# Top-k threshold search with precomputed next candidates, unchained mask comparisons, and interleaved low-part splits of the scan state

A Trainium2 kernel in raw Bass, reviewed for correctness before it was run.

## The reference

~~~python
import numpy as np
import jax
import jax.numpy as jnp
def _softmax(x, axis=-1):
    return jax.nn.softmax(x, axis=axis)
def _gelu(x):
    return jax.nn.gelu(x, approximate=True)
def _silu(x):
    return jax.nn.silu(x)
def _sigmoid(x):
    return jax.nn.sigmoid(x)
def _layernorm(x, axis=-1, eps=1e-05):
    m = jnp.mean(x, axis=axis, keepdims=True)
    v = jnp.var(x, axis=axis, keepdims=True)
    return (x - m) / jnp.sqrt(v + eps)
def _scatter_add(tgt, idx, src, axis=0):
    return tgt.at[idx].add(src)
def _segment_sum(src, seg, n):
    return jax.ops.segment_sum(src, seg, n)
kernel_name = 'mk_decoder_postln_d1_seqx_r4_52bafe'
def setup_inputs(seed: int=0):
    np.random.seed(seed)
    _w = jnp.asarray
    def _rec_inputs():
        import jax
        import jax.numpy as jnp
        _rk = jax.random.key(seed)
        x = -0.0002928 + 1 * jax.random.normal(jax.random.fold_in(_rk, 1), (2, 1024, 256), jnp.float32)
        _lenS = 1024 - jax.random.randint(jax.random.fold_in(_rk, 7), (2,), 0, max(1, 1024 // 4) + 1, jnp.int32)
        _lenS2 = 64 - jax.random.randint(jax.random.fold_in(_rk, 8), (2,), 0, max(1, 64 // 4) + 1, jnp.int32)
        _ctx_1024P = jax.random.normal(jax.random.fold_in(_rk, 11), (2, 16, 256), jnp.float32)
        _ctx_1024c = jax.random.dirichlet(jax.random.fold_in(_rk, 511), 0.3 * jnp.ones((16,), jnp.float32), (2, 64))
        _ctx_1024t = jnp.einsum('bsk,bkd->bsd', _ctx_1024c, _ctx_1024P)
        _ctx_1024t = _ctx_1024t * jax.lax.rsqrt(jnp.mean(jnp.square(_ctx_1024t)) + 1e-12) * 0.953939
        ctx_1024 = 4.13588e-05 + 0.999923 * (_ctx_1024t + 0.3 * jax.random.normal(jax.random.fold_in(_rk, 611), (2, 64, 256), jnp.float32))
        return (x, ctx_1024)
    x, ctx_1024 = _rec_inputs()
    def _L0_attn_setup():
        import jax, jax.numpy as jnp
        import numpy as np
        B, T, D_MODEL, D_STATE = (8, 512, 256, 64)
        key = jax.random.key(seed)
        ks = jax.random.split(key, 10)
        def lecun(k, shape):
            fan_in = shape[0]
            return jax.random.normal(k, shape, dtype=jnp.float32) / jnp.sqrt(jnp.float32(fan_in))
        return {'x': jax.random.normal(ks[0], (B, T, D_MODEL), dtype=jnp.float32), 'W_in': lecun(ks[1], (D_MODEL, D_STATE)), 'b_in': jnp.zeros((D_STATE,), dtype=jnp.float32), 'W_gate': lecun(ks[2], (D_MODEL, D_MODEL)), 'b_gate': jnp.zeros((D_MODEL,), dtype=jnp.float32), 'W_out': lecun(ks[3], (D_MODEL, D_MODEL)), 'b_out': jnp.zeros((D_MODEL,), dtype=jnp.float32), 'A': lecun(ks[4], (D_STATE, D_STATE)) * 0.1, 'Bm': lecun(ks[5], (D_STATE, D_STATE)), 'C': lecun(ks[6], (D_MODEL, D_STATE)), 'D': lecun(ks[7], (D_MODEL, D_STATE))}
    _L0_attn_all = _L0_attn_setup()
    _L0_attn_in = {k: v for k, v in _L0_attn_all.items() if k in ('W_in', 'b_in', 'W_gate', 'b_gate', 'W_out', 'b_out', 'A', 'Bm', 'C', 'D')}
    del _L0_attn_all
    def _L0_xattn_setup():
        import jax, jax.numpy as jnp
        import numpy as np
        import math
        EMBED_DIM = 256
        NUM_HEADS = 16
        D_K = EMBED_DIM // NUM_HEADS
        B, S_DEC, S_ENC = (4, 256, 512)
        key = jax.random.key(seed)
        ks = jax.random.split(key, 12)
        s = 1.0 / math.sqrt(EMBED_DIM)
        return {'Q_decoder': jax.random.normal(ks[0], (B, S_DEC, EMBED_DIM), jnp.float32), 'K_encoder': jax.random.normal(ks[1], (B, S_ENC, EMBED_DIM), jnp.float32), 'V_encoder': jax.random.normal(ks[2], (B, S_ENC, EMBED_DIM), jnp.float32), 'Wq': jax.random.normal(ks[3], (EMBED_DIM, EMBED_DIM), jnp.float32) * s, 'bq': jnp.zeros((EMBED_DIM,), jnp.float32), 'Wk': jax.random.normal(ks[4], (EMBED_DIM, EMBED_DIM), jnp.float32) * s, 'bk': jnp.zeros((EMBED_DIM,), jnp.float32), 'Wv': jax.random.normal(ks[5], (EMBED_DIM, EMBED_DIM), jnp.float32) * s, 'bv': jnp.zeros((EMBED_DIM,), jnp.float32), 'Wo': jax.random.normal(ks[6], (EMBED_DIM, EMBED_DIM), jnp.float32) * s, 'bo': jnp.zeros((EMBED_DIM,), jnp.float32)}
    _L0_xattn_all = _L0_xattn_setup()
    _L0_xattn_in = {k: v for k, v in _L0_xattn_all.items() if k in ('Wq', 'bq', 'Wk', 'bk', 'Wv', 'bv', 'Wo', 'bo')}
    del _L0_xattn_all
    def _L0_ffn_setup():
        import jax, jax.numpy as jnp
        import numpy as np
        B, S, H = (4, 512, 256)
        E = 8
        GS = 2
        NG = E // GS
        F = int(H * 4 * (2.0 / 3.0))
        key = jax.random.key(seed)
        ks = jax.random.split(key, 7)
        sc_h = 1.0 / np.sqrt(H)
        sc_f = 1.0 / np.sqrt(F)
        return {'x': jax.random.normal(ks[0], (B, S, H), dtype=jnp.float32), 'Wr': jax.random.normal(ks[1], (H, E), dtype=jnp.float32) * sc_h, 'br': jnp.zeros((E,), dtype=jnp.float32), 'W_up': jax.random.normal(ks[2], (NG, H, F), dtype=jnp.float32) * sc_h, 'b_up': jax.random.normal(ks[3], (NG, F), dtype=jnp.float32) * 0.01, 'W_down': jax.random.normal(ks[4], (E, F, H), dtype=jnp.float32) * sc_f, 'b_down': jax.random.normal(ks[5], (E, H), dtype=jnp.float32) * 0.01}
    _L0_ffn_all = _L0_ffn_setup()
    _L0_ffn_in = {k: v for k, v in _L0_ffn_all.items() if k in ('Wr', 'br', 'W_up', 'b_up', 'W_down', 'b_down')}
    del _L0_ffn_all
    return {'x': x, 'ctx_1024': ctx_1024, 'L0_attn_W_in': _L0_attn_in['W_in'], 'L0_attn_b_in': _L0_attn_in['b_in'], 'L0_attn_W_gate': _L0_attn_in['W_gate'], 'L0_attn_b_gate': _L0_attn_in['b_gate'], 'L0_attn_W_out': _L0_attn_in['W_out'], 'L0_attn_b_out': _L0_attn_in['b_out'], 'L0_attn_A': _L0_attn_in['A'], 'L0_attn_Bm': _L0_attn_in['Bm'], 'L0_attn_C': _L0_attn_in['C'], 'L0_attn_D': _L0_attn_in['D'], 'L0_xattn_Wq': _L0_xattn_in['Wq'], 'L0_xattn_bq': _L0_xattn_in['bq'], 'L0_xattn_Wk': _L0_xattn_in['Wk'], 'L0_xattn_bk': _L0_xattn_in['bk'], 'L0_xattn_Wv': _L0_xattn_in['Wv'], 'L0_xattn_bv': _L0_xattn_in['bv'], 'L0_xattn_Wo': _L0_xattn_in['Wo'], 'L0_xattn_bo': _L0_xattn_in['bo'], 'L0_ffn_Wr': _L0_ffn_in['Wr'], 'L0_ffn_br': _L0_ffn_in['br'], 'L0_ffn_W_up': _L0_ffn_in['W_up'], 'L0_ffn_b_up': _L0_ffn_in['b_up'], 'L0_ffn_W_down': _L0_ffn_in['W_down'], 'L0_ffn_b_down': _L0_ffn_in['b_down']}
def reference(x, ctx_1024, L0_attn_W_in, L0_attn_b_in, L0_attn_W_gate, L0_attn_b_gate, L0_attn_W_out, L0_attn_b_out, L0_attn_A, L0_attn_Bm, L0_attn_C, L0_attn_D, L0_xattn_Wq, L0_xattn_bq, L0_xattn_Wk, L0_xattn_bk, L0_xattn_Wv, L0_xattn_bv, L0_xattn_Wo, L0_xattn_bo, L0_ffn_Wr, L0_ffn_br, L0_ffn_W_up, L0_ffn_b_up, L0_ffn_W_down, L0_ffn_b_down):
    import jax
    import jax.numpy as jnp
    def _L0_attn_ref(x, W_in, b_in, W_gate, b_gate, W_out, b_out, A, Bm, C, D):
        import jax, jax.numpy as jnp
        import numpy as np
        B, T, D_MODEL, D_STATE = (8, 512, 256, 64)
        u = x @ W_in + b_in
        gate = jax.nn.sigmoid(x @ W_gate + b_gate)
        u_t_first = jnp.swapaxes(u, 0, 1)
        h0 = jnp.zeros((x.shape[0], A.shape[0]), dtype=x.dtype)
        def step(h, u_t):
            h = h @ A + u_t @ Bm
            return (h, h)
        _, hs = jax.lax.scan(step, h0, u_t_first)
        hs = jnp.swapaxes(hs, 0, 1)
        y = jnp.einsum('btn,dn->btd', hs, C) + jnp.einsum('btn,dn->btd', u, D)
        y = y * gate
        return y @ W_out + b_out
    def _L0_xattn_ref(Q_decoder, K_encoder, V_encoder, Wq, bq, Wk, bk, Wv, bv, Wo, bo):
        import jax, jax.numpy as jnp
        import numpy as np
        import math
        EMBED_DIM = 256
        NUM_HEADS = 16
        D_K = EMBED_DIM // NUM_HEADS
        B, S_DEC, S_ENC = (4, 256, 512)
        b, sd, d = Q_decoder.shape
        se = K_encoder.shape[1]
        Q = (Q_decoder @ Wq + bq).reshape(b, sd, NUM_HEADS, D_K).transpose(0, 2, 1, 3)
        K = (K_encoder @ Wk + bk).reshape(b, se, NUM_HEADS, D_K).transpose(0, 2, 1, 3)
        V = (V_encoder @ Wv + bv).reshape(b, se, NUM_HEADS, D_K).transpose(0, 2, 1, 3)
        scores = jnp.einsum('bhqd,bhkd->bhqk', Q, K) / math.sqrt(D_K)
        attn = jax.nn.softmax(scores, axis=-1)
        out = jnp.einsum('bhqk,bhkd->bhqd', attn, V)
        out = out.transpose(0, 2, 1, 3).reshape(b, sd, d)
        return out @ Wo + bo
    def _L0_ffn_ref(x, Wr, br, W_up, b_up, W_down, b_down):
        import jax, jax.numpy as jnp
        import numpy as np
        B, S, H = (4, 512, 256)
        E = 8
        GS = 2
        NG = E // GS
        F = int(H * 4 * (2.0 / 3.0))
        b, s, h = x.shape
        n_tok = b * s
        k = n_tok // E
        xf = x.reshape(n_tok, h)
        logits = xf @ Wr + br
        Sm = jax.nn.softmax(logits, axis=-1)
        G_t, idx_t = jax.lax.top_k(Sm.T, k)
        G = G_t.T
        idx = idx_t.T
        tokens = xf[idx]
        group = jnp.arange(E) // GS
        Wu = W_up[group]
        bu = b_up[group]
        mid = jax.nn.silu(jnp.einsum('keh,ehf->kef', tokens, Wu) + bu)
        out = jnp.einsum('kef,efh->keh', mid, W_down) + b_down
        y = jnp.zeros_like(xf).at[idx].add(G[..., None] * out)
        return y.reshape(b, s, h)
    x = _layernorm(x + _L0_attn_ref(x, L0_attn_W_in, L0_attn_b_in, L0_attn_W_gate, L0_attn_b_gate, L0_attn_W_out, L0_attn_b_out, L0_attn_A, L0_attn_Bm, L0_attn_C, L0_attn_D), axis=-1)
    x = _layernorm(x + _L0_xattn_ref(x, ctx_1024, ctx_1024, L0_xattn_Wq, L0_xattn_bq, L0_xattn_Wk, L0_xattn_bk, L0_xattn_Wv, L0_xattn_bv, L0_xattn_Wo, L0_xattn_bo), axis=-1)
    x = _layernorm(x + _L0_ffn_ref(x, L0_ffn_Wr, L0_ffn_br, L0_ffn_W_up, L0_ffn_b_up, L0_ffn_W_down, L0_ffn_b_down), axis=-1)
    return x
_drawn_inputs = setup_inputs
def setup_inputs(seed=0):
    import zlib
    import numpy as np
    out = dict(_drawn_inputs(seed))
    spreads = {'L0_attn_b_in': (0.0, 0.1),
     'L0_attn_b_gate': (0.0, 0.378),
     'L0_attn_b_out': (0.0, 0.1),
     'L0_xattn_bq': (0.0, 0.1),
     'L0_xattn_bk': (0.0, 2.0),
     'L0_xattn_bv': (0.0, 0.1),
     'L0_xattn_bo': (0.0, 0.1),
     'L0_ffn_br': (0.0, 0.1)}
    factors = {'L0_ffn_b_up': 25.417, 'L0_ffn_b_down': 8.0}
    for name, (base, spread) in spreads.items():
        noise = np.random.default_rng([zlib.crc32(name.encode()), seed]).standard_normal(out[name].shape)
        drawn = base * np.exp(spread * noise) if base else spread * noise
        out[name] = jnp.asarray(drawn.astype(out[name].dtype))
    for name, factor in factors.items():
        out[name] = (out[name] * factor).astype(out[name].dtype)
    return out
~~~

## The kernel before

This version passed the check below.

Parts that the change does not touch are left out, as marked.

~~~python
from contextlib import ExitStack
import concourse.bass as bass
from concourse import mybir
def decoder_block(
    nc, x, ctx, w_in, b_in, w_gate, b_gate, w_out, b_out, a_mat, b_mat, c_mat, d_mat,
    wq, bq, wk, bk, wv, bv, wo, bo, wr, br, w_up, b_up, w_down, b_down, out,
):
    F32, F32R, BF16 = mybir.dt.float32, mybir.dt.float32r, mybir.dt.bfloat16
    I32, U32 = mybir.dt.int32, mybir.dt.uint32
    ALU, ACT, AX = mybir.AluOpType, mybir.ActivationFunctionType, mybir.AxisListType
    B, T, D = x.shape
    P = 128
    KC = D // P
    TOK = B * T
    L = 16
    CH = T // L
    NT = TOK // P
    NB = 4
    BLK = TOK // NB
    TPB = BLK // P
    NS = w_in.shape[1]
    SE = ctx.shape[1]
    DK = 16
    HD = D // DK
    PR = HD // 2
    E = wr.shape[1]
    TOP = TOK // E
    NG = w_up.shape[0]
    GS = E // NG
    F = w_up.shape[2]
    FC = -(-F // P)
    FW = [min(P, F - f * P) for f in range(FC)]
    RW = D + E
    EPS = 1e-5
    SCALE = DK ** -0.5
    ROUNDS = 15
    KQ = 3 * 32
    LAG = {"z1": -5, "mx": 2, "nmt": 6, "sc": 7, "pv": 11, "att": 12, "z2": 13, "x2t": 15, "lg": 16}
    LOW_BY_DVE = 5
    BY_POOL = 8
    UNITS = range(LAG["z1"], NT + LAG["lg"])
    LEVELS = [1 << k for k in range(6)]
    es = ExitStack()
    with es:
        def dram(name, shape):
            return nc.dram_tensor(name, shape, F32, kind="Internal").ap()
# ... lines 47 to 67 left out
        ident_b = place("ident_b", [P, P], BF16)
        same_expert = place("same_expert", [P, P], BF16)
        before_b = place("before_b", [P, P], BF16)
        chunk_before_b = place("chunk_before_b", [P, P], BF16)
        even_to_odd_b = place("even_to_odd_b", [P, P], BF16)
        own_odd_to_even_b = place("own_odd_to_even_b", [P, P], BF16)
        pidx = place("pidx", [P, 1], I32)
        pbits = place("pbits", [P, 8], I32)
        pf = place("pf", [P, 8], F32)
        col_i = place("col_i", [P, P], I32)
        col_f = place("col_f", [P, P], F32)
        colm_i = place("colm_i", [P, P], I32)
        colm_f = place("colm_f", [P, P], F32)
        col7_f = place("col7_f", [P, P], F32)
        half_mask = place("half_mask", [P, 2], F32)
        mask_hi3 = place("mask_hi3", [P, 8], F32)
        mask_lo3 = place("mask_lo3", [P, 8], F32)
        mask_16 = place("mask_16", [P, 16], F32)
        steps = place("steps", [P, ROUNDS, 3], I32)
        reset_g = place("reset_g", [P, E, NT], BF16)
        reset_e = place("reset_e", [P, E * B, NT // B], BF16)
        tok_i = place("tok_i", [P, NT], I32)
        junk_m = place("junk_m", [P, 1], F32)
        step_f = place("step_f", [P, NT], F32)
        chunk16 = place("chunk16", [P, B], F32)
        col8_i = place("col8_i", [P, P], I32)
        digit_b = place("digit_b", [P, 16, E], BF16)
        warm = place("warm", [P, 1], F32)
        mask_own = place("mask_own", [P, E], F32)
        b_in_c = place("b_in_c", [P, 1], F32)
        b_gate_c = place("b_gate_c", [P, KC], F32)
        bq_c = place("bq_c", [P, KC], F32)
        bk_c = place("bk_c", [P, KC], F32)
        bk3_c = place("bk3_c", [P, PR], F32)
        bk3h = place("bk3h", [P, 2, PR], F32)
        bv_row = place("bv_row", [1, D], F32)
        br_all = place("br_all", [P, E], F32)
# ... lines 105 to 113 left out
        X = place("X", [P, NT, RW], F32)
# ... lines 115 to 117 left out
        XH = place("XH", [P, NB, KC, BLK], F32R)
        XL = place("XL", [P, NB, KC, BLK], F32R)
        YH = place("YH", [P, NB, KC, BLK], F32R, offset_of["XH"])
        YL = place("YL", [P, NB, KC, BLK], F32R, offset_of["XL"])
        QH = place("QH", [P, 2, KC, BLK], F32R, offset_of["XH"])
        QL = place("QL", [P, 2, KC, BLK], F32R, offset_of["XL"])
        HU = place("HU", [P, TOK], F32)
        NMT = place("NMT", [P, 2, BLK], F32R, offset_of["HU"])
        X2T = place("X2T", [P, 2, D], F32, end_of["NMT"])
        HUH = place("HUH", [P, TOK], F32R)
        HUL = place("HUL", [P, TOK], F32R)
        PT1 = place("PT1", [P, PR, BLK], F32, offset_of["HUH"])
        G = place("G", [P, NB, KC, BLK], F32)
        X1H = [place(f"X1H{r}", [P, KC, BLK], F32R, offset_of["G"] + 8192 * r) for r in range(2)]
        X1L = [place(f"X1L{r}", [P, KC, BLK], F32R, offset_of["G"] + 8192 * r + 4096) for r in range(2)]
        QS = place("QS", [P, 2, PR, BLK], F32R)
        PT0 = place("PT0", [P, PR, BLK], F32)
        PT = [PT0, PT1]
        WIN = [place(n, [P, KC, P], F32R) for n in ("WINH", "WINL")]
        WG = [place(n, [P, KC, D], F32R) for n in ("WGH", "WGL")]
        WOUT = [place(n, [P, KC, D], F32R) for n in ("WOUTH", "WOUTL")]
        WQ = [place(n, [P, KC, D], F32R) for n in ("WQH", "WQL")]
        WO = [place(n, [P, KC, D], F32R) for n in ("WOH", "WOL")]
        W1 = [place(n, [P, D], F32R) for n in ("W1H", "W1L")]
        KS = place("KS", [P, PR, B, P], F32R)
        KM = place("KM", [P, B, KC, HD // KC, SE], F32R)
        VB = place("VB", [P, B, PR, 2, DK + 1], F32)
        ATT = place("ATT", [P, TPB, D], F32)
        ATH = place("ATH", [P, 2, KC, P], F32R)
        ATL = place("ATL", [P, 2, KC, P], F32R)
        PW = place("PW", [NS, L + 1, NS], F32, offset_of["ATT"])
        PB = place("PB", [NS, 5, NS], F32, end_of["PW"])
        TW = place("TW", [NS, 9, NS], F32)
        HS = place("HS", [NS, B, CH + 1], F32)
        NMF = place("NMF", [P, TPB, HD], F32)
        NMS = place("NMS", [P, 2, TPB, PR, 2, 2], F32R)
        REC = place("REC", [P, 2, HD], F32)
        SEL = place("SEL", [32, PR, P], F32R)
# ... lines 156 to 180 left out
        XG = place("XG", [P, NT, RW], F32)
        FTH = place("FTH", [P, 2, KC, GS * TOP], F32R, offset_of["X"])
        FTL = place("FTL", [P, 2, KC, GS * TOP], F32R, end_of["FTH"])
        MF = place("MF", [P, 3, GS * TOP], F32)
        MH = place("MH", [P, 2, FC, GS * TOP], F32R)
        ML = place("ML", [P, 2, FC, GS * TOP], F32R)
        OHH = place("OHH", [P, NT, 16, E], BF16, offset_of["MH"])
        OHL = place("OHL", [P, NT, 16, E], BF16, end_of["OHH"])
        OHC = place("OHC", [P, NT, 16, E], BF16, end_of["OHL"])
        OHS = place("OHS", [P, NT, 16, E], BF16, end_of["OHC"])
        step_b = place("step_b", [P, NT, P], BF16, end_of["OHS"])
        WUR = place("WUR", [P, 2, KC, F], F32)
        WUH = place("WUH", [P, 2, KC, F], F32R)
        WUL = place("WUL", [P, 2, KC, F], F32R)
        WDR = place("WDR", [P, 2, FC, D], F32)
        WDH = place("WDH", [P, 3, FC, D], F32R)
        WDL = place("WDL", [P, 3, FC, D], F32R)
        BDR = place("BDR", [1, 2, D], F32)
        BDH = place("BDH", [1, 3, D], F32R)
        BDL = place("BDL", [1, 3, D], F32R)
        OUT = place("OUT", [P, 4, D], F32)
        Y = place("Y", [P, NT, D], F32, offset_of["MH"])
        top[0] = offset_of["ML"]
        S2 = place("S2", [P, NT, E], F32)
        mxl = place("mxl", [P, NT], F32)
        lm = place("lm", [P, NT, E], F32)
        ex = place("ex", [P, NT, E], F32)
        sm = place("sm", [P, NT], F32)
        rcp = place("rcp", [P, NT], F32)
        ST = place("ST", [P, P], F32)
        junk = place("junk", [P, 3, P], BF16)
        cand = place("cand", [P, ROUNDS, 3], I32)
        cnt = place("cnt", [P, ROUNDS, 3], BF16)
        best = place("best", [P, ROUNDS + 1, 4], F32)
        rt = place("rt", [P, E], F32)
        thr = place("thr", [P, E], F32)
        gt = place("gt", [P, E, NT], BF16)
        ge = place("ge", [P, E, NT], BF16)
        eq = place("eq", [P, E, NT], BF16)
        cig = place("cig", [P, E, NT], BF16)
        cie = place("cie", [P, E * B, NT // B], BF16)
        cxg = place("cxg", [P, E, NT], BF16)
        cxe = place("cxe", [P, E, NT], BF16)
        sl = [place(f"sl{k}", [P, E, NT], F32) for k in range(5)]
        sl_i = place("sl_i", [P, 3, E, NT], I32)
        sl_f = place("sl_f", [P, 2, NT, E], BF16)
        ym = place("ym", [P, 16, E], F32)
        lk = place("lk", [P, 16], F32)
        lh = place("lh", [P, 8, 16], F32)
        assert top[0] <= end_of["ML"]
        bank = [es.enter_context(nc.psum_tensor(f"bank{k}", [P, 512], F32)) for k in range(8)]
        def sem(name):
            return es.enter_context(nc.semaphore(name))
# ... lines 234 to 251 left out
        POWERS = [1 << k for k in range(9)]
# ... lines 253 to 274 left out
        KSP = [(0, 1, 2), (3, 4), (5, 6), (7,), (), ()]
# ... lines 276 to 284 left out
        Y_UNIT = {2: -1, 3: 2}
# ... lines 286 to 338 left out
        for step in expert_steps:
            if step[0] == "up":
                product(step, step[2] % 3)
            else:
                for c in range(2):
                    product(step + (c,), (5 if step[0] == "gt" else 3) + c)
        def bank_of(name):
            return bank[turn_of[name][0]]
        def wait_filled(eng, name):
# ... lines 348 to 356 left out
        def wait_down_low(eng, e):
            eng.wait_ge(*((wd_lo, e + 1) if e < LOW_BY_DVE else (wd_lo_dve, e + 1 - LOW_BY_DVE)))
        def phase2_over(eng):
            wait_moved(eng, ("lg", NT - 1))
        def sem_filled(name):
            return filled[turn_of[name][0]]
        def sem_moved(name):
            return moved[turn_of[name][0]]
        x_in = [sem(f"x_in{n}") for n in range(NB)]
# ... lines 366 to 419 left out
        def _(sp):
# ... lines 421 to 520 left out
            for q in range(NT // 2):
                sp.wait_ge(ln3_out, 3 * (q // 2) + 2 if q % 2 == 0 else 3 * (q // 2) + 3)
                if q % 2:
                    sp.wait_ge(ln3_out_dve, q // 2 + 1)
# ... lines 525 to 529 left out
        def _(pool):
            link = chain(pool, pool_step)
            link(pool.memset(ident[:], 0.0))
            pool.affine_select(out=ident[:], in_=ident[:], compare_op=ALU.not_equal, fill=1.0,
                               base=0, pattern=[[-1, P]], channel_multiplier=1).then_inc(ident_made, 1)
            pool.memset(win_s[:, :, 0:NS], 0.0).then_inc(win_zero, 1)
            pool.wait_ge(win_zero, 1)
            link(pool.memset(mx_s[NS:P, 0:NS], 0.0))
            pool.wait_ge(ident_made, 1)
            pool.tensor_copy(mx_s[NS:P, NS:P], ident[NS:P, NS:P]).then_inc(mx_made, 1)
            pool.wait_ge(mx_made, 1)
            link(pool.memset(HU[0:NS, :].rearrange("p (b i c) -> p b i c", b=B, i=L)[:, :, 0, :], 0.0))
            pool.memset(HS[:, :, 0:1], 0.0).then_inc(starts_zero, 1)
            pool.wait_ge(starts_zero, 1)
            link(pool.memset(neg_half[:], -0.5))
            link(pool.iota(pidx[:], pattern=[[0, 1]], base=0, channel_multiplier=1))
            link(pool.iota(col_i[:], pattern=[[1, P]], base=0, channel_multiplier=0))
            link(pool.iota(tok_i[:], pattern=[[0, B], [2, NT // B]], base=0, channel_multiplier=0))
            for j in range(3):
                link(pool.memset(steps[:, 0, j:j + 1], (j + 1) << 28))
            link(pool.memset(reset_g[:], 1.0))
            link(pool.memset(reset_g[:, :, 0:1], 0.0))
            link(pool.memset(reset_e[:], 1.0))
            link(pool.memset(reset_e[:, :, 0:1], 0.0))
            link(pool.memset(ones_b[:], 1.0))
            link(pool.memset(ones_r[:].bitcast(F32), 1.0))
            pool.memset(ones_f[:], 1.0).then_inc(pool_consts, 1)
            pool.wait_ge(pool_consts, 1)
            pool.memset(VB[:], 0.0).then_inc(vb_init, 1)
            pool.wait_ge(vb_init, 1)
            link(pool.memset(VB[0:SE, :, :, 0, DK:DK + 1], 1.0))
            pool.memset(VB[SE:P, :, :, 1, DK:DK + 1], 1.0).then_inc(vb_init, 1)
            pool.wait_ge(vb_init, 2)
            pool.wait_ge(bias1_in, 16 * 3)
            for n in range(NB):
                wait_filled(pool, ("xt", n, KC - 1))
                xs = X[:, TPB * n:TPB * (n + 1), 0:D]
                pool.tensor_tensor(xs, xs, b_out_all[:].unsqueeze(1).to_broadcast([P, TPB, D]), ALU.add)\
# ... lines 568 to 575 left out
            for c in range(KC):
                wait_moved(pool, ("kt", c))
                for b in range(B):
                    pool.tensor_tensor(
                        KM[:, b, c], kt_s[:, c, b * SE:(b + 1) * SE].unsqueeze(1).to_broadcast([P, HD // KC, SE]),
                        mask_hi3[:].unsqueeze(2).to_broadcast([P, HD // KC, SE]), ALU.mult).then_inc(km_made, 1)
            def gated_low(n):
                for c in range(KC):
# ... lines 584 to 588 left out
            for part in range(2):
                js = slice(part * PR // 2, (part + 1) * PR // 2)
                pool.wait_ge(ks_hi, part + 1)
                pool.tensor_tensor(KS[32:64, js], ksf_s[32:64, js].rearrange("p j b h k -> p j b (h k)"),
                                   KS[32:64, js].bitcast(F32), ALU.subtract).then_inc(ks_made, 1)
                pool.wait_ge(ks_made, part + 2)
            gated_low(1)
            def scale(k, width=1, shifted=True):
# ... lines 597 to 602 left out
                if shifted:
                    pool.tensor_scalar(shift[:, k:k + 1], mean_var[:, k, 0:1], rstd[:, k:k + 1], -1.0,
                                       ALU.mult, ALU.mult).then_inc(ln_scale, 1)
            for g in UNITS:
                n = block_of(g, "x1t")
# ... lines 608 to 619 left out
                if live(g, "z2"):
# ... lines 621 to 623 left out
                    if t < BY_POOL:
                        pool.tensor_scalar(X[:, t, 0:D], X[:, t, 0:D], mean_var[:, k, 0:1], rstd[:, k:k + 1],
                                           ALU.subtract, ALU.mult).then_inc(ln2_out, 1)
            phase2_over(pool)
            def up_low(g):
# ... lines 629 to 667 left out
        def _(act):
# ... lines 669 to 677 left out
            def x_high(n):
                for c in range(KC):
                    wait_filled(act, ("xt", n, c))
                    act.activation(XH[:, n, c], bank_of(("xt", n, c))[:], ACT.Copy).then_inc(xh_made, 1)
            x_high(0)
            for n in range(NB):
# ... lines 684 to 688 left out
                act.activation(HU[NS:P, n * BLK:(n + 1) * BLK], bank_of(("u", n))[NS:P, :], ACT.Identity,
                               bias=b_in_c[NS:P, :]).then_inc(sem_moved(("u", n)), 1)
                m = POWERS[n]
                wait_filled(act, ("tw", m))
# ... lines 693 to 700 left out
            for i in range(L):
# ... lines 702 to 708 left out
                if i % 2 == 1:
# ... lines 710 to 712 left out
                    act.activation(G[:, n, c], bank_of(("gate", g))[:], ACT.Sigmoid,
                                   bias=b_gate_c[:, c:c + 1]).then_inc(sem_moved(("gate", g)), 1)
            act.wait_ge(kv_in, 128)
            act.wait_ge(head_masks, 2)
            for k in range(len(LEVELS)):
# ... lines 718 to 721 left out
                for j in KSP[k]:
                    wait_filled(act, ("ks", j))
                    got = bank_of(("ks", j))[0:KQ, 0:B * SE].rearrange("p (b s) -> p b s", b=B)
                    for h in range(2):
                        last = act.activation(ksf_s[0:KQ, j, :, h, :], got, ACT.Identity,
                                              bias=bk3h[0:KQ, h, j:j + 1], scale=half_mask[0:KQ, h:h + 1])
                    last.then_inc(sem_moved(("ks", j)), 1)
                if k in (1, 3):
                    js = slice(k // 2 * PR // 2, (k // 2 + 1) * PR // 2)
# ... lines 731 to 746 left out
            def normalise(which, t):
                k = norm_at[which, t]
                act.wait_ge(*((ln_scale, t + 1) if which == 1 else (ln3_shift, t // 4 + 1)))
                r = Y[:, t, :] if which == 3 else X[:, t, 0:D]
                act.activation(r, r, ACT.Identity, bias=shift[:, k:k + 1], scale=rstd[:, k:k + 1])\
                    .then_inc(ln1_out if which == 1 else ln3_out, 1)
            def exps(m, j):
                if j == 0 and m == 0:
# ... lines 755 to 759 left out
                act.activation(PT[m % 2][:, j, :], bank_of(("sc", m, j))[:], ACT.Exp, scale=SCALE)\
                    .then_inc(sem_moved(("sc", m, j)), 1)
            for g in UNITS:
                n = block_of(g, "x1t")
# ... lines 764 to 799 left out
                if live(g, "att"):
                    t = g - LAG["att"]
                    wait_filled(act, ("att", t))
                    if t >= 2:
                        wait_filled(act, ("z2", t - 2))
                    act.activation(ATH[:, t % 2], bank_of(("att", t))[:, 0:D], ACT.Copy).then_inc(ath_made, 1)
                if live(g, "x2t"):
                    t = g - LAG["x2t"]
# ... lines 808 to 810 left out
                    act.activation(X2T[:, t % 2, :], bank_of(("x2t", t))[:, 0:D], ACT.Copy)\
                        .then_inc(sem_moved(("x2t", t)), 1)
            act.wait_ge(lm_made, 1)
            act.activation(ex[:], lm[:], ACT.Exp).then_inc(ex_made, 1)
# ... lines 815 to 838 left out
            for step in expert_steps:
                g = step[1]
                if step[0] == "gt":
                    for c in range(KC):
                        wait_filled(act, ("gt", g, c))
                        if g >= 2:
                            wait_filled(act, ("up", g - 2, FC - 1))
# ... lines 846 to 862 left out
        def _(pe):
# ... lines 864 to 880 left out
            ALLP = slice(None)
# ... lines 882 to 1092 left out
            def x2_transposed(t):
                pe.wait_ge(*((ln2_out, t + 1) if t < BY_POOL else (ln2_out_dve, t - BY_POOL + 1)))
                o = turn(("x2t", t))
                for c in range(KC):
# ... lines 1097 to 1137 left out
            o = turn("st")
            pe.transpose(o[:, 0:P], S2[:].rearrange("p t e -> p (t e)"), ident[:]).then_inc(filled[0], 1)
            pe.wait_ge(masks_made, 1)
            for r in range(ROUNDS):
                o = turn(("tot", r))
                pe.wait_ge(cnt_made, r + 1)
                pe.matmul(o[:, 0:3], same_expert[:], cnt[:, r, :], start=True, stop=True)\
                    .then_inc(sem_filled(("tot", r)), 1)
            pe.wait_ge(rt_made, 1)
            o = turn("thr")
            pe.matmul(o[:, 0:E], ones_f[:], rt[:], start=True, stop=True).then_inc(filled[3], 1)
            pe.wait_ge(prefix_in, 1)
            rows_g = cig[:, :, NT - 1:NT].to_broadcast([P, E, NT])
# ... lines 1151 to 1184 left out
            def up(g, f):
                if f == 0:
                    pe.wait_ge(wu_hi, g + 1)
                    wait_up_low(pe, g)
                    wait_moved(pe, ("gt", g, 0))
                    wait_moved(pe, ("gt", g, 1))
                o = turn(("up", g, f))
                cols = slice(f * P, f * P + FW[f])
# ... lines 1193 to 1214 left out
        def _(dve):
            link = chain(dve, dve_step)
            def low(w, src, n):
                dve.wait_ge(w_hi, n)
                dve.tensor_tensor(w[1][:], src[:], w[0][:].bitcast(F32), ALU.subtract).then_inc(w_lo, 1)
            low(WIN, win_s, 1)
            def x_low(n):
                for c in range(KC):
                    dve.wait_ge(xh_made, KC * n + c + 1)
                    dve.tensor_tensor(XL[:, n, c], bank_of(("xt", n, c))[:], XH[:, n, c].bitcast(F32), ALU.subtract)\
                        .then_inc(sem_moved(("xt", n, c)), 1)
            x_low(0)
            wait_filled(dve, "ab")
# ... lines 1228 to 1245 left out
            def masks(part):
# ... lines 1247 to 1282 left out
                if part == 9:
                    dve.tensor_scalar(junk_m[:], col_f[:, 0:1], 0.0, None, ALU.mult).then_inc(masks_made, 1)
            def between_steps(i):
                if i == 0:
# ... lines 1287 to 1295 left out
                if i == 8:
                    dve.wait_ge(kv_in, 128)
                    dve.tensor_copy(wk3_s[:], wk_s[:].rearrange("p c (j s) -> p (c j) s", s=32).unsqueeze(2)
                                    .to_broadcast([P, KC * PR, 3, 32])).then_inc(wk3_made, 1)
                if i == 10:
                    dve.wait_ge(pool_consts, 1)
# ... lines 1302 to 1316 left out
            for i in range(L):
# ... lines 1318 to 1320 left out
                dst = hu4[:, :, i + 1, :] if i + 1 < L else HS[:, :, 1:CH + 1]
                dve.tensor_copy(dst, got).then_inc(sem_moved(name), 1)
                if i % 2 == 1 and 4 + i // 2 < 9:
                    m = POWERS[4 + i // 2]
# ... lines 1325 to 1328 left out
            for k, d in enumerate(LEVELS):
# ... lines 1330 to 1335 left out
                dve.tensor_tensor(HS[:, :, 1 + d:CH + 1], HS[:, :, 1 + d:CH + 1],
                                  bank_of(name)[0:NS, 0:B * (CH - d)].rearrange("p (b c) -> p b c", b=B), ALU.add)\
                    .then_inc(sem_moved(name), 1)
                if k < 2:
                    wait_filled(dve, ("v", k))
# ... lines 1341 to 1346 left out
                    if k < 4:
                        masks(2 * k + 2)
            wait_moved(dve, ("carry", 5))
            dve.tensor_copy(hu4[:, :, 0, :], HS[:, :, 0:CH]).then_inc(h_start, 1)
            def state_low(n):
                dve.wait_ge(hu_hi, n + 1)
                cols = slice(n * BLK, (n + 1) * BLK)
                dve.tensor_tensor(HUL[:, cols], HU[:, cols], HUH[:, cols].bitcast(F32), ALU.subtract)\
                    .then_inc(hu_lo, 1)
            for q in range(4):
                name = ("cor", q)
                wait_filled(dve, name)
                i0 = 1 if q == 0 else 0
                to = hu4[:, :, 4 * q + i0:4 * q + 4, :]
                got = bank_of(name)[0:NS, :].rearrange("p (i b c) -> p b i c", i=4, b=B)[:, :, i0:, :]
                dve.tensor_tensor(to, to, got, ALU.add).then_inc(sem_moved(name), 1)
                if q == 2:
                    state_low(0)
            for n in range(1, NB):
                state_low(n)
            def gated(n):
                for c in range(KC):
                    wait_filled(dve, ("y", n, c))
                    wait_moved(dve, ("gate", 2 * n + c))
                    dve.tensor_tensor(G[:, n, c], bank[2 + c][:], G[:, n, c], ALU.mult).then_inc(moved[2 + c], 1)
                if n == 0:
                    for c in range(KC):
                        dve.wait_ge(y_hi, KC * n + c + 1)
                        dve.tensor_tensor(YL[:, n, c], G[:, n, c], YH[:, n, c].bitcast(F32), ALU.subtract)\
                            .then_inc(y_lo_dve, 1)
            gated(0)
            gated(1)
            def add(which, t, name):
                if t % TPB == 0:
                    dve.wait_ge(xb_added if which == 1 else bo_added, t // TPB + 1)
                wait_filled(dve, name)
                r = X[:, t, 0:D]
                dve.tensor_tensor(r, bank_of(name)[:, 0:D], r, ALU.add).then_inc(sem_moved(name), 1)
            def statistics(which, t, name):
                wait_moved(dve, name)
                k = norm_at[which, t]
                dve.bn_stats(bn6[:, k, :], X[:, t, 0:D]).then_inc(ln_stats, 1)
            def mean_variance(which, t):
                k = norm_at[which, t]
                dve.wait_ge(ln_stats, k + 1)
                dve.bn_aggr(mean_var[:, k, :], bn6[:, k, :]).then_inc(ln_var, 1)
            def x1_low(g, c):
                n = block_of(g, "x1t")
                if n is not None:
                    dve.wait_ge(x1h_made, KC * n + c + 1)
                    dve.tensor_tensor(X1L[n % 2][:, c], bank[c][:], X1H[n % 2][:, c].bitcast(F32), ALU.subtract)\
                        .then_inc(moved[c], 1)
            def maxima(t, c):
# ... lines 1400 to 1402 left out
                dve.tensor_reduce(NMF[:, t % 2, c * half:(c + 1) * half],
                                  bank_of(name)[:].rearrange("p (h k) -> p h k", k=SE), AX.X, ALU.max,
                                  negate=True).then_inc(sem_moved(name), 1)
            def by_pair(t):
                return NMF[:, t % 2, :].rearrange("p (j h) -> p j h", h=2)
# ... lines 1408 to 1421 left out
            def inverse_sums(t):
                wait_filled(dve, ("pv", t))
                dve.reciprocal(REC[:, t % 2, :].unsqueeze(2), weighted_sums(t)[:, :, DK:DK + 1]).then_inc(rec_made, 1)
            def attended(t):
                dve.wait_ge(rec_made, t + 1)
                if t >= TPB:
                    wait_filled(dve, ("att", t - TPB))
                dve.tensor_tensor(ATT[:, t % TPB, :].rearrange("p (h d) -> p h d", d=DK), weighted_sums(t)[:, :, 0:DK],
                                  REC[:, t % 2, :].unsqueeze(2).to_broadcast([P, HD, DK]), ALU.mult)\
                    .then_inc(sem_moved(("pv", t)), 1)
            for g in UNITS:
                for c in range(KC):
# ... lines 1434 to 1450 left out
                if live(g, "lg"):
# ... lines 1452 to 1455 left out
                    dve.tensor_tensor(lgt[:, t, :], bank_of(("lg", t))[:, 0:E], br_all[:], ALU.add)\
                        .then_inc(sem_moved(("lg", t)), 1)
                if live(g, "mx"):
                    maxima_high(mx)
# ... lines 1460 to 1465 left out
                for c in range(KC):
                    n = block_of(g - c, "q")
                    if n is not None:
                        dve.wait_ge(q_hi, KC * n + c + 1)
                        dve.scalar_tensor_tensor(QL[:, n % 2, c], bank_of(("q", n, c))[:], bq_c[:, c:c + 1],
                                                 QH[:, n % 2, c].bitcast(F32), ALU.add, ALU.subtract)\
                            .then_inc(sem_moved(("q", n, c)), 1)
                if live(g - 1, "z2") and z2 - 1 >= BY_POOL:
                    k = norm_at[2, z2 - 1]
                    dve.wait_ge(ln_pool, k + 1)
                    dve.tensor_scalar(X[:, z2 - 1, 0:D], X[:, z2 - 1, 0:D], mean_var[:, k, 0:1], rstd[:, k:k + 1],
                                      ALU.subtract, ALU.mult).then_inc(ln2_out_dve, 1)
                if live(g, "att"):
                    t = g - LAG["att"]
                    dve.wait_ge(ath_made, t + 1)
                    dve.tensor_tensor(ATL[:, t % 2].rearrange("p c k -> p (c k)"), bank_of(("att", t))[:, 0:D],
                                      ATH[:, t % 2].rearrange("p c k -> p (c k)").bitcast(F32), ALU.subtract)\
                        .then_inc(sem_moved(("att", t)), 1)
                if live(g, "z2"):
                    add(2, z2, ("z2", z2))
                    statistics(2, z2, ("z2", z2))
            phase2_over(dve)
            link(dve.tensor_reduce(mxl[:], lgt[:], AX.X, ALU.max))
            dve.tensor_tensor(lm[:], lgt[:], mxl[:].unsqueeze(2).to_broadcast([P, NT, E]), ALU.subtract)\
                .then_inc(lm_made, 1)
            dve.wait_ge(ex_made, 1)
            link(dve.tensor_reduce(sm[:], ex[:], AX.X, ALU.add))
            link(dve.reciprocal(rcp[:], sm[:]))
            dve.tensor_tensor(S2[:], ex[:], rcp[:].unsqueeze(2).to_broadcast([P, NT, E]), ALU.mult)\
                .then_inc(s2_made, 1)
            link(dve.memset(best[:, 0, 0:1], 0.0))
            wait_filled(dve, "st")
            dve.tensor_copy(ST[:], bank[0][:, 0:P]).then_inc(moved[0], 1)
            wait_moved(dve, "st")
            dve.wait_ge(masks_made, 1)
            link(dve.tensor_copy(cand[:, 0, :], steps[:, 0, :]))
            for r in range(ROUNDS):
                for j in range(3):
                    last = dve.tensor_scalar(junk[:, j, :], ST[:], cand[:, r, j:j + 1].bitcast(F32), 0.0, ALU.is_ge,
                                             ALU.add, accum_out=cnt[:, r, j:j + 1])
                last.then_inc(cnt_made, 1)
                name = ("tot", r)
                wait_filled(dve, name)
                dve.scalar_tensor_tensor(best[:, r, 1:4], bank_of(name)[:, 0:3], TOP - 0.5,
                                         cand[:, r, :].bitcast(F32), ALU.is_ge, ALU.mult)\
                    .then_inc(sem_moved(name), 1)
                wait_moved(dve, name)
                link(dve.tensor_reduce(best[:, r + 1, 0:1], best[:, r, :], AX.X, ALU.max))
                if r + 1 < ROUNDS:
                    link(dve.tensor_tensor(cand[:, r + 1, :], steps[:, r + 1, :],
                                           best[:, r + 1, 0:1].bitcast(I32).to_broadcast([P, 3]), ALU.bitwise_or))
            dve.tensor_scalar(rt[:], ident[:, 0:E], best[:, ROUNDS, 0:1], None, ALU.mult).then_inc(rt_made, 1)
            wait_filled(dve, "thr")
            dve.tensor_copy(thr[:], bank[3][:, 0:E]).then_inc(moved[3], 1)
            wait_moved(dve, "thr")
            probs = S2[:].rearrange("p t e -> p e t")
            limit = thr[:].unsqueeze(2).to_broadcast([P, E, NT])
            flat = lambda t: t[:].rearrange("p e t -> p (e t)")
            link(dve.tensor_tensor(gt[:], probs, limit, ALU.is_gt))
            link(dve.tensor_tensor(ge[:], probs, limit, ALU.is_ge))
            link(dve.tensor_tensor(eq[:], ge[:], gt[:], ALU.subtract))
            link(dve.tensor_tensor_scan(flat(cig), flat(reset_g), flat(gt), 0.0, ALU.mult, ALU.add))
            link(dve.tensor_tensor_scan(flat(cie), flat(reset_e), flat(eq), 0.0, ALU.mult, ALU.add))
            link(dve.tensor_tensor(cxg[:], cig[:], gt[:], ALU.subtract))
            dve.tensor_tensor(flat(cxe), flat(cie), flat(eq), ALU.subtract).then_inc(prefix_in, 1)
            dve.tensor_scalar(sl[2][:], ge[:], -4096.0, 4096.0, ALU.mult, ALU.add)
            wait_filled(dve, "pg")
            dve.tensor_tensor(flat(sl[0]), bank[4][:, 0:P], flat(gt), ALU.mult).then_inc(moved[4], 1)
            wait_filled(dve, "pe")
            dve.tensor_tensor(flat(sl[1]), bank[5][:, 0:P], flat(eq), ALU.mult).then_inc(moved[5], 1)
            wait_moved(dve, "pe")
            link(dve.tensor_tensor(sl[3][:], sl[0][:], sl[1][:], ALU.add))
            link(dve.tensor_tensor(sl_i[:, 0], sl[3][:], sl[2][:], ALU.add))
            dve.tensor_scalar(sl_i[:, 1], sl_i[:, 0], 4, None, ALU.logical_shift_right)
            link(dve.tensor_scalar(sl_i[:, 2], sl_i[:, 0], 15, None, ALU.bitwise_and))
            dve.tensor_copy(sl_f[:], sl_i[:, 1:3].rearrange("p k e t -> p k t e")).then_inc(slots_made, 1)
            dve.wait_ge(slots_made, 1)
            h = NT // 2
            def one_hot(out, k, b):
# ... lines 1545 to 1559 left out
            dve.tensor_tensor(ym[:], bank[6][:, 0:P].rearrange("p (s e) -> p s e", e=E),
                              mask_own[:].unsqueeze(1).to_broadcast([P, 16, E]), ALU.mult).then_inc(moved[6], 1)
            wait_moved(dve, "ids")
            link(dve.tensor_reduce(lk[:], ym[:], AX.X, ALU.add))
            dve.tensor_tensor(lh[:], lk[:].unsqueeze(1).to_broadcast([P, 8, 16]),
                              mask_lo3[:].unsqueeze(2).to_broadcast([P, 8, 16]), ALU.mult).then_inc(lh_made, 1)
            wait_filled(dve, "idx")
            dve.tensor_copy(idx[:], bank[7][:, 0:16]).then_inc(idx_made, 1)
            def experts_out(e):
                for h in range(2):
# ... lines 1570 to 1573 left out
                    dve.tensor_scalar(OUT[:, s % 4, :], bank[3 + h][:, 0:D], XG[:, s, D + e:D + e + 1], None,
                                      ALU.mult).then_inc(moved[3 + h], 1)
            low_after = {("up", 3, 1): 5, ("up", 3, 4): 6, ("dn", 4): 7}
            for step in expert_steps:
                g = step[1]
                if step[0] == "gt":
                    for c in range(KC):
                        dve.wait_ge(fth_made, KC * g + c + 1)
                        dve.tensor_tensor(FTL[:, g % 2, c], bank[5 + c][:], FTH[:, g % 2, c].bitcast(F32),
                                          ALU.subtract).then_inc(moved[5 + c], 1)
                if step[0] == "up":
                    f = step[2]
# ... lines 1586 to 1591 left out
                    dve.tensor_tensor(ML[0:w, g % 2, f], MF[0:w, q % 3], MH[0:w, g % 2, f].bitcast(F32),
                                      ALU.subtract).then_inc(ml_made, 1)
                    if f == 2 and 2 <= g + 1 < NG:
                        dve.wait_ge(wu_hi, g + 2)
                        dve.tensor_tensor(WUL[:, (g + 1) % 2], WUR[:, (g + 1) % 2], WUH[:, (g + 1) % 2].bitcast(F32),
                                          ALU.subtract).then_inc(wu_lo_dve, 1)
                if step[0] == "dn":
                    experts_out(g)
# ... lines 1600 to 1609 left out
            for q in range(NT // 4 + 1):
# ... lines 1611 to 1617 left out
                if q:
                    k = 2 * NT + 4 * (q - 1)
                    dve.wait_ge(ln_pool, 2 * NT + q)
                    dve.scalar_tensor_tensor(shift[:, k:k + 4].unsqueeze(2), mean_var[:, k:k + 4, 0:1], -1.0,
                                             rstd[:, k:k + 4].unsqueeze(2), ALU.mult, ALU.mult).then_inc(ln3_shift, 1)
                    r = Y[:, 4 * q - 1, :]
                    dve.tensor_scalar(r, r, mean_var[:, k + 3, 0:1], rstd[:, k + 3:k + 4], ALU.subtract, ALU.mult)\
                        .then_inc(ln3_out_dve, 1)
_INPUTS = ["x", "ctx_1024", "L0_attn_W_in", "L0_attn_b_in", "L0_attn_W_gate", "L0_attn_b_gate", "L0_attn_W_out",
# ... lines 1627 to 1629 left out
def kernel(**inputs):
# ... lines 1631 to 1635 left out
    for name in _INPUTS:
        a = np.ascontiguousarray(inputs[name])
        arrays[f"in_{name}"] = a
        args.append(nc.dram_tensor(f"in_{name}", a.shape, mybir.dt.from_np(a.dtype), kind="ExternalInput").ap())
    out = nc.dram_tensor("out", arrays["in_x"].shape, mybir.dt.float32, kind="ExternalOutput").ap()
# ... lines 1641 to 1643 left out
~~~

## The change

The search that finds each expert's score threshold two bits at a time has a serial chain in every round. The change takes the bitwise OR out of that chain: while the PE sums the counts, the DVE already forms every possible next candidate in `follow`. Once the totals arrive, it masks those that do not hold and takes one maximum, which gives the next candidates and the carried base together. Two chained waits among the mask comparisons are dropped, and the low parts of state blocks 2 and 3 are computed between the gating steps so that gating can start earlier.

~~~diff
--- before.py
+++ after.py
@@ -82,9 +82,9 @@
         half_mask = place("half_mask", [P, 2], F32)
         mask_hi3 = place("mask_hi3", [P, 8], F32)
         mask_lo3 = place("mask_lo3", [P, 8], F32)
         mask_16 = place("mask_16", [P, 16], F32)
-        steps = place("steps", [P, ROUNDS, 3], I32)
+        steps = place("steps", [P, ROUNDS, 4], I32)
         reset_g = place("reset_g", [P, E, NT], BF16)
         reset_e = place("reset_e", [P, E * B, NT // B], BF16)
         tok_i = place("tok_i", [P, NT], I32)
         junk_m = place("junk_m", [P, 1], F32)
@@ -208,11 +208,11 @@
         sm = place("sm", [P, NT], F32)
         rcp = place("rcp", [P, NT], F32)
         ST = place("ST", [P, P], F32)
         junk = place("junk", [P, 3, P], BF16)
-        cand = place("cand", [P, ROUNDS, 3], I32)
+        cand = place("cand", [P, ROUNDS + 1, 4], I32)
+        follow = place("follow", [P, ROUNDS, 4, 4], I32)
         cnt = place("cnt", [P, ROUNDS, 3], BF16)
-        best = place("best", [P, ROUNDS + 1, 4], F32)
         rt = place("rt", [P, E], F32)
         thr = place("thr", [P, E], F32)
         gt = place("gt", [P, E, NT], BF16)
         ge = place("ge", [P, E, NT], BF16)
@@ -544,10 +544,10 @@
             link(pool.memset(neg_half[:], -0.5))
             link(pool.iota(pidx[:], pattern=[[0, 1]], base=0, channel_multiplier=1))
             link(pool.iota(col_i[:], pattern=[[1, P]], base=0, channel_multiplier=0))
             link(pool.iota(tok_i[:], pattern=[[0, B], [2, NT // B]], base=0, channel_multiplier=0))
-            for j in range(3):
-                link(pool.memset(steps[:, 0, j:j + 1], (j + 1) << 28))
+            for j in range(4):
+                link(pool.memset(steps[:, 0, j:j + 1], (j + 1) % 4 << 28))
             link(pool.memset(reset_g[:], 1.0))
             link(pool.memset(reset_g[:, :, 0:1], 0.0))
             link(pool.memset(reset_e[:], 1.0))
             link(pool.memset(reset_e[:, :, 0:1], 0.0))
@@ -1361,10 +1361,9 @@
                 got = bank_of(name)[0:NS, :].rearrange("p (i b c) -> p b i c", i=4, b=B)[:, :, i0:, :]
                 dve.tensor_tensor(to, to, got, ALU.add).then_inc(sem_moved(name), 1)
                 if q == 2:
                     state_low(0)
-            for n in range(1, NB):
-                state_low(n)
+            state_low(1)
             def gated(n):
                 for c in range(KC):
                     wait_filled(dve, ("y", n, c))
                     wait_moved(dve, ("gate", 2 * n + c))
@@ -1374,9 +1373,11 @@
                         dve.wait_ge(y_hi, KC * n + c + 1)
                         dve.tensor_tensor(YL[:, n, c], G[:, n, c], YH[:, n, c].bitcast(F32), ALU.subtract)\
                             .then_inc(y_lo_dve, 1)
             gated(0)
+            state_low(2)
             gated(1)
+            state_low(3)
             def add(which, t, name):
                 if t % TPB == 0:
                     dve.wait_ge(xb_added if which == 1 else bo_added, t // TPB + 1)
                 wait_filled(dve, name)
@@ -1492,9 +1493,8 @@
             link(dve.tensor_reduce(sm[:], ex[:], AX.X, ALU.add))
             link(dve.reciprocal(rcp[:], sm[:]))
             dve.tensor_tensor(S2[:], ex[:], rcp[:].unsqueeze(2).to_broadcast([P, NT, E]), ALU.mult)\
                 .then_inc(s2_made, 1)
-            link(dve.memset(best[:, 0, 0:1], 0.0))
             wait_filled(dve, "st")
             dve.tensor_copy(ST[:], bank[0][:, 0:P]).then_inc(moved[0], 1)
             wait_moved(dve, "st")
             dve.wait_ge(masks_made, 1)
@@ -1503,28 +1503,30 @@
                 for j in range(3):
                     last = dve.tensor_scalar(junk[:, j, :], ST[:], cand[:, r, j:j + 1].bitcast(F32), 0.0, ALU.is_ge,
                                              ALU.add, accum_out=cnt[:, r, j:j + 1])
                 last.then_inc(cnt_made, 1)
+                nxt = steps[:, r + 1, :] if r + 1 < ROUNDS else steps[:, 0, 3:4].to_broadcast([P, 4])
+                link(dve.tensor_tensor(follow[:, r], cand[:, r, :].unsqueeze(2).to_broadcast([P, 4, 4]),
+                                       nxt.unsqueeze(1).to_broadcast([P, 4, 4]), ALU.bitwise_or))
                 name = ("tot", r)
                 wait_filled(dve, name)
-                dve.scalar_tensor_tensor(best[:, r, 1:4], bank_of(name)[:, 0:3], TOP - 0.5,
-                                         cand[:, r, :].bitcast(F32), ALU.is_ge, ALU.mult)\
-                    .then_inc(sem_moved(name), 1)
+                held = follow[:, r, 0:3, :].bitcast(F32)
+                dve.scalar_tensor_tensor(held, bank_of(name)[:, 0:3].unsqueeze(2).to_broadcast([P, 3, 4]),
+                                         TOP - 0.5, held, ALU.is_ge, ALU.mult).then_inc(sem_moved(name), 1)
                 wait_moved(dve, name)
-                link(dve.tensor_reduce(best[:, r + 1, 0:1], best[:, r, :], AX.X, ALU.max))
-                if r + 1 < ROUNDS:
-                    link(dve.tensor_tensor(cand[:, r + 1, :], steps[:, r + 1, :],
-                                           best[:, r + 1, 0:1].bitcast(I32).to_broadcast([P, 3]), ALU.bitwise_or))
-            dve.tensor_scalar(rt[:], ident[:, 0:E], best[:, ROUNDS, 0:1], None, ALU.mult).then_inc(rt_made, 1)
+                link(dve.tensor_reduce(cand[:, r + 1, :].bitcast(F32),
+                                       follow[:, r].bitcast(F32).rearrange("p v j -> p j v"), AX.X, ALU.max))
+            dve.tensor_scalar(rt[:], ident[:, 0:E], cand[:, ROUNDS, 3:4].bitcast(F32), None, ALU.mult)\
+                .then_inc(rt_made, 1)
             wait_filled(dve, "thr")
             dve.tensor_copy(thr[:], bank[3][:, 0:E]).then_inc(moved[3], 1)
             wait_moved(dve, "thr")
             probs = S2[:].rearrange("p t e -> p e t")
             limit = thr[:].unsqueeze(2).to_broadcast([P, E, NT])
             flat = lambda t: t[:].rearrange("p e t -> p (e t)")
-            link(dve.tensor_tensor(gt[:], probs, limit, ALU.is_gt))
+            dve.tensor_tensor(gt[:], probs, limit, ALU.is_gt)
             link(dve.tensor_tensor(ge[:], probs, limit, ALU.is_ge))
-            link(dve.tensor_tensor(eq[:], ge[:], gt[:], ALU.subtract))
+            dve.tensor_tensor(eq[:], ge[:], gt[:], ALU.subtract)
             link(dve.tensor_tensor_scan(flat(cig), flat(reset_g), flat(gt), 0.0, ALU.mult, ALU.add))
             link(dve.tensor_tensor_scan(flat(cie), flat(reset_e), flat(eq), 0.0, ALU.mult, ALU.add))
             link(dve.tensor_tensor(cxg[:], cig[:], gt[:], ALU.subtract))
             dve.tensor_tensor(flat(cxe), flat(cie), flat(eq), ALU.subtract).then_inc(prefix_in, 1)
~~~

## The check

The check is the build for the chip, then a run in the instruction-level simulator with its race detector on. The run must end, and the outputs must be finite and agree with the reference within bounds. The ways it can end:

A. it passes
B. a data race: two accesses to the same memory (SBUF, PSUM or DRAM) that nothing orders, a PSUM bank conflict among them
C. a semaphore race: a wait that different increments can meet, or an increment or clear that is not ordered with a wait and can change what the wait sees
D. deadlock or hang: instructions wait on each other for ever, whether the build finds the cycle, the simulator stops, or the run times out
E. NaN or inf turns up in an output or on the way
F. wrong values: finite, but they differ from the reference by more than the check allows
G. a read of memory that was never written or still holds another tile's data, or an access out of bounds
H. the build refuses the kernel: no space, an operand or instruction that the hardware rules do not allow, or a check of the builder such as low-precision accumulation
I. the chip stops the program with an error

## The review, before the run

**Search values.** `steps[:, 0, :]` becomes [1, 2, 3, 0] << 28, since `%` binds before `<<`. Column 3 of `cand` is therefore the base. `follow[v, j] = cand[v] | nxt[j]`. The totals zero the rows v = 0..2 that fail `TOP - 0.5`, and row 3 always survives. The step bits of one round lie above those of the next, so the maximum over v is the largest held candidate ORed with step j.

In the last round `nxt` is the zero column, so `cand[:, ROUNDS, 3:4]` is the old `best[:, ROUNDS, 0:1]`. Bit patterns stay at or below 0x3fffffff, so none is NaN or inf. Multiplying by 1.0 is exact, and positive floats order like their bits. A base of 0 gives subnormal patterns only after several rounds; with 256 of 2048 softmax values kept, round 0 should already lift the base to 0x30000000.

**Order inside a round.** The OR is linked before `held` is overwritten in place. The masking posts `sem_moved(name)`, and `wait_moved(dve, name)` precedes the reduction. The reduction is linked before the next round reads `cand[:, r + 1]`. The PE still waits for `cnt_made` at r + 1, and each `tot` bank is still released once per round.

**Shapes and bounds.** `cand` has 16 rows and its largest index is 15. `steps[:, r + 1]` is guarded by `r + 1 < ROUNDS`. The reduction takes [P, 4, 4] with v innermost into [P, 4]. The masking has one PSUM input, a zero-stride broadcast of three written columns. Same-size bitcasts of I32 slices, outputs included, follow the style already in use.

**Unwritten bytes.** `steps[:, 1:, 3]` must be filled by code that is left out. A shift of the whole row `steps[:, r, :]` gives zero there. A fill naming only columns 0:3 would leave it unwritten and spoil every later round. This is a doubtful place.

**Dropped links.** `gt` has no wait of its own, but `ge` follows on the DVE and is linked. `eq` is followed by the linked scan into `cig` before the scan into `cie` reads it. The passing version already relies on in-order completion this way: `sl_i[:, 1]` is unlinked, the write of `sl_i[:, 2]` is linked, then both are read. The PE reads these tensors only after `prefix_in`.

**State splits.** The DVE order is now low(0), low(1), gated(0), low(2), gated(1), low(3). `hu_lo` still counts blocks 0 to 3 in order from one engine. gated(0) needs y(0), hence `hu_lo` at 1; gated(1) needs y(1), hence 2. Y_UNIT puts y(2) and y(3) in units −1 and 2, after both splits.

ACT must already supply all four `hu_hi` before the first `y_hi`, or the old order would have hung. A cycle needs the PE to wait for `hu_lo` at 3 or 4 before y(0) or y(1). That wait is not shown, but the early low(0) inside the `cor` loop points to per-block waits.

`NMT` and `X2T` reuse `HU`, and `PT1` reuses `HUH`/`HUL`. Their writers come after PE work that follows the y products, which had to wait on `hu_lo`.

**Space.** `steps` grows by 60 bytes per partition. In the scratch over `ML`, `cand` adds 76, `follow` adds 960 and `best` frees 256. The total is about 11.9 KB against 24,576, so the assert holds. The scratch is used after `phase2_over(dve)`, and `ML` is rewritten only after `idx` is filled. From the visible declarations the whole of SBUF seems to have a few KB to spare.

**Counts.** The links removed and added shift `dve_step` totals, but `chain` appears to count at build time, and nothing visible waits on a fixed value.

Least trusted: the unseen fill of `steps` column 3, then the PE's wait on `hu_lo`.

A 88, B 2, C 1, D 3, E 1, F 2, G 2, H 1, I 0.

Forecast: A.

## The result

The version passed the check.

## Which parts matter

Each of these was run through the same check:

- the change without its part at lines 548 to 1366 (from `for j in range(3):`) of the kernel before: read memory that it had not written, or went out of bounds ("RuntimeError: Attempt to read data for sbuf tensor steps_71 (id: 28) accessed memory that's partially uninitialized")

## Why

**The search values.** The masking multiplies rows 0 to 2 of `follow` by 1.0 or 0.0, through `held = follow[:, r, 0:3, :].bitcast(F32)`. Row 3, the carried base, is never masked, so the maximum over v always has a survivor. Each round's step bits lie above those of the next round, and all patterns stay at or below 0x3fffffff. Float order therefore equals bit order, and the maximum is the largest held candidate with step j already ORed in.

In the last round `steps[:, 0, 3:4].to_broadcast([P, 4])` ORs in zero. Column 3 of `cand[:, ROUNDS]` is thus the threshold that `rt` reads. A nonzero step there could have raised the threshold (not run).

**Column 3 of `steps`.** The added column makes `range(4)` necessary. `(j + 1) % 4 << 28` gives 1, 2, 3 and 0 in bits 28 and 29, so column 3 of row 0 is written as zero.

The run that takes back the part at lines 548 to 1366 stops with "accessed memory that's partially uninitialized" on `steps_71`. With `range(3)` the declaration has four columns and the memsets fill three. That run does not say which read met the gap first. The candidates are the left-out code that fills later rows and the copy into `cand[:, 0, :]`; the last round's `nxt` reads the same column, but after that copy.

The full change passes, so `steps[:, r + 1, 3]` was written before each round read it. Its value must also leave the chosen set right.

**Order inside a round.** The OR is linked before `held` is overwritten in place. The masking increments `sem_moved(name)`, and `wait_moved(dve, name)` stands before the reduction. The reduction is linked before the next round reads `cand[:, r + 1]`. Dropping the link on the OR would leave a same-engine read after write with no other DVE operation between the two, just the wait for the totals, which does not cover the OR (not run).

**Dropped links.** `gt` loses its wait, but the linked `ge` follows it on the same queue before `eq` reads both. `eq` loses its wait, but the linked scan into `cig` stands before the scan into `cie` reads it. Had `ge` also lost its link, `eq` would have read a tensor whose writer was directly in front of it (not run). The full version passed with the race detector on.

**State splits.** The DVE still runs blocks 0, 1, 2, 3 in order, so `hu_lo` rises as before. Only its third and fourth increments come later, after gated(0) and gated(1). This needs the PE to issue y(0) before a wait for `hu_lo` at 3, and y(1) before a wait at 4. Those waits are in lines left out above; the pass shows that no cycle arises. `PT1` lies over `HUH` and `HUL`, and `NMT` and `X2T` lie over `HU`. The race detector found no early writer there.

**What stays open.** The range 548 to 1366 also takes in the old `state_low` loop. By its line numbers that run restored the loop beside the two later calls. It stopped on `steps`, so it says nothing about the splits. No run separates the search, the dropped links and the splits from one another.

**Space.** In the scratch over `ML`, `follow` adds 960 bytes, `cand` adds 76, and `best` frees 256, per partition. The build accepted it.

## On a chip

The dropped links rest on DVE order plus a wait on one later instruction. The Trainium skill's page "VectorE: DVE Perf Modes" reports that on trn2 a semaphore or one intervening DVE instruction removed the stale read between neighbours, and `ge` and the `cig` scan supply that here. Nothing shown is a run of this kernel on a chip.

## The review in hindsight

The forecast was right. What decided it was closing the value argument and the waits separately: "row 3 always survives", then "`wait_moved(dve, name)` precedes the reduction", then "The reduction is linked before the next round reads `cand[:, r + 1]`". It gave the dropped links a concrete closer each, `ge` and the scan into `cig`, instead of trusting queue order alone.

Its least trusted place was "the unseen fill of `steps` column 3". The run with the memset part taken back failed on exactly that tensor with an uninitialised read, so a slip in filling that column does show in this check. The review looked at rows 1 onward; the part tried supplies column 3 of row 0, whose value the review had worked out as [1, 2, 3, 0].

The review marked its second doubt, the PE's wait on `hu_lo`, as inferred from the early low(0). The pass agrees with it, but no separate run confirms the reasoning.

## What to carry to other kernels

When a change widens a table by a column, find every write that fills it and check that the new column is reached, including rows derived from the first one; here the old three-column fill led to an uninitialised read. When same-engine waits are dropped, name the later linked instruction that stands between each writer and its reader. The Trainium skill's page "VectorE: DVE Perf Modes" shows that neighbours on the VectorE with nothing between them can read stale data.
